# A change to a kernel

A Trainium2 kernel in raw Bass. Each change is traced through the code before it is run; then its result is given, and at the end why.

## The inputs

From the reference program:

~~~python
kernel_name = 'mk_metaformer_d4_conv_nchw256_r4_b13ede'
~~~

The reference program's inputs, by name, type and shape:

~~~text
x: float32 [4, 64, 16, 16]
L0_conv_fc_w: float32 [64, 64]
L0_conv_fc_b: float32 [64]
L0_conv_dist_w: float32 [16, 64]
L0_conv_bn_gamma: float32 [64]
L0_conv_bn_beta: float32 [64]
L0_ffn_router_w: float32 [8, 64]
L0_ffn_w1: float32 [8, 682, 64]
L0_ffn_w2: float32 [8, 64, 682]
L0_ffn_w3: float32 [8, 682, 64]
L1_conv_Wq: float32 [64, 64]
L1_conv_Wk: float32 [16, 64]
L1_conv_Wv: float32 [16, 64]
L1_conv_gamma_q: float32 [64]
L1_conv_beta_q: float32 [64]
L1_conv_gamma_v: float32 [16]
L1_conv_beta_v: float32 [16]
L1_conv_pos_w: float32 [16, 1, 7, 7]
L1_conv_pos_b: float32 [16]
L1_ffn_Wr: float32 [64, 8]
L1_ffn_br: float32 [8]
L1_ffn_W1: float32 [8, 64, 128]
L1_ffn_b1: float32 [8, 128]
L1_ffn_W2: float32 [8, 128, 64]
L1_ffn_b2: float32 [8, 64]
L1_ffn_gamma: float32 [64]
L1_ffn_beta: float32 [64]
L2_conv_w_qkv: float32 [384, 64, 3, 3]
L2_conv_head_scale: float32 [8]
L2_conv_w_out: float32 [64, 128, 1, 1]
L2_conv_gamma: float32 [64]
L2_conv_beta: float32 [64]
L2_ffn_gate_w: float32 [64, 8]
L2_ffn_gate_b: float32 [8]
L2_ffn_w1: float32 [8, 64, 256]
L2_ffn_b1: float32 [8, 256]
L2_ffn_w2: float32 [8, 256, 64]
L2_ffn_b2: float32 [8, 64]
L3_conv_w_l: float32 [32, 64, 3, 3]
L3_conv_s_l: float32 [32]
L3_conv_o_l: float32 [32]
L3_conv_w_r: float32 [32, 64, 3, 3]
L3_conv_s_r: float32 [32]
L3_conv_o_r: float32 [32]
L3_conv_w_t: float32 [32, 64, 3, 3]
L3_conv_s_t: float32 [32]
L3_conv_o_t: float32 [32]
L3_conv_w_b: float32 [32, 64, 3, 3]
L3_conv_s_b: float32 [32]
L3_conv_o_b: float32 [32]
L3_conv_w2: float32 [64, 32, 3, 3]
L3_conv_s2: float32 [64]
L3_conv_o2: float32 [64]
L3_conv_w1: float32 [64, 64, 1, 1]
L3_conv_s1: float32 [64]
L3_conv_o1: float32 [64]
L3_ffn_W_gat: float32 [64, 16]
L3_ffn_att_src: float32 [4, 4]
L3_ffn_att_dst: float32 [4, 4]
L3_ffn_b_gat: float32 [16]
L3_ffn_ln_gamma: float32 [16]
L3_ffn_ln_beta: float32 [16]
L3_ffn_W1: float32 [4, 64, 128]
L3_ffn_b1: float32 [4, 128]
L3_ffn_W2: float32 [4, 128, 64]
L3_ffn_b2: float32 [4, 64]
L3_ffn_edge_index: int32 [2, 262144]
~~~

## The kernel

This version passes the check below. Parts that the changes do not touch are left out, as marked.

~~~python
from contextlib import ExitStack
import numpy as np
import concourse.bass as bass
from concourse import mybir
F32 = mybir.dt.float32
F32R = mybir.dt.float32r
F16 = mybir.dt.float16
I32 = mybir.dt.int32
ALU = mybir.AluOpType
ACT = mybir.ActivationFunctionType
AX = mybir.AxisListType
P = 128
C = 64
B, HH, WW = 4, 16, 16
N = HH * WW
T = B * N
NB = T // P
HALF = 512
BIG = 1.0e30
class Chain:
    def __init__(self, sem):
        self.sem, self.n, self.base = sem, 0, 0
# ... lines 23 to 26 left out
    def go_on(self, ins):
        ins.then_inc(self.sem, 1)
        self.n += 1
# ... lines 30 to 33 left out
        self.nc, self.ctx, self.sems, self.norms, self.backs, self.pads = nc, ctx, {}, 0, 0, 0
        self.dve_step = Chain(self.sem("dve_step"))
        self.act_step = Chain(self.sem("act_step"))
        sb = lambda name, shape: ctx.enter_context(nc.sbuf_tensor(name, shape, F32))
        self.X = sb("X", [P, NB, C])
# ... lines 39 to 44 left out
        self.Y2 = sb("Y2", [P, HALF])
        self.ident = sb("ident", [P, P])
        self.PS = ctx.enter_context(nc.psum_tensor("PS", [P, 8, HALF], F32))
    def sem(self, name):
        if name not in self.sems:
            self.sems[name] = self.nc.alloc_semaphore(name)
        return self.sems[name]
    def retire(self):
        kept = ("dve_step", "act_step", "norm_", "y_", "padded_zero", "early_", "l3k_")
        done = [n for n in self.sems if not n.startswith(kept)]
        self.nc.clear_and_free_semaphores([self.sems.pop(n) for n in done])
        self.nc.all_engine_barrier()
def over(ap, shape):
    return ap.unsqueeze(2).broadcast_to(shape)
def norm_vector(v, m, eps):
    k = m.norms + 1
    do = lambda ins: m.dve_step(v, ins)
    var, dev, rdev = (m.stat[:, j, :] for j in range(1, 4))
    full = [P, NB, C]
# ... lines 64 to 84 left out
        for low in range(2):
# ... lines 86 to 92 left out
        last = t.transpose(m.PS[0:C, j // 4, (j % 4) * P:(j % 4 + 1) * P], m.Xn[:, j, :], m.ident[:])
# ... lines 94 to 96 left out
def back_tensor(t, m, stacked=False):
    t.wait_ge(m.sem("y_ready"), m.backs + 1)
    if stacked:
        for j in range(NB // 2):
            last = t.transpose(m.PS[:, 7, j * P:(j + 1) * P], m.Y2[:, j * P:(j + 1) * P], m.ident[:])
    else:
        for j in range(NB):
            last = t.transpose(m.PS[:, 7, j * C:(j + 1) * C], m.Y[:, j * P:(j + 1) * P], m.ident[0:C, 0:C])
    last.then_inc(m.sem("y_turned"), 1)
# ... lines 106 to 110 left out
def back_vector(v, m, stacked=False):
    y, view = turned_result(m, stacked)
    v.wait_ge(m.sem("y_turned"), m.backs + 1)
    m.dve_step(v, v.tensor_tensor(view(m.X), view(m.X), y, ALU.add))
def batch_stats_vector(v, m, rows, src, stats, agg, eps, gamma, beta, scale, shift, tag):
    do = lambda ins: m.dve_step(v, ins)
# ... lines 117 to 130 left out
    do = lambda ins: m.dve_step(v, ins)
# ... lines 132 to 143 left out
    do = lambda ins: m.dve_step(v, ins)
# ... lines 145 to 149 left out
        do(v.match_replace(out=marked[:, b, 0:wide + 8 - keep], in_to_replace=top8[:, b, :],
                           in_values=p16[:, b, 0:wide + 8 - keep], imm_value=-2 * BIG))
# ... lines 152 to 197 left out
        sb = lambda name, shape: ctx.enter_context(nc.sbuf_tensor("l0c_" + name, shape, F32))
# ... lines 199 to 204 left out
        edge = sb("edge", [P, NB, C + 1])
# ... lines 206 to 209 left out
        sig, lo = sb("sig", [C, T]), sb("lo", [C, T])
        S = lambda name: m.sem("l0c_" + name)
# ... lines 212 to 377 left out
            v.tensor_tensor(m.Y[:], lo[:], sig[:], ALU.mult).then_inc(m.sem("y_ready"), 1)
# ... lines 379 to 382 left out
HP = -(-HID // -(-HID // P))
HT = [(j * HP, min(HP, HID - j * HP)) for j in range(-(-HID // HP))]
RAWS = 2
RING0, HIDS, LAG = 3, 6, 4
class L0Weights:
    def __init__(self, nc, ctx, m):
        sb = lambda name, shape, dt=F32: ctx.enter_context(nc.sbuf_tensor("l0w_" + name, shape, dt))
        self.m = m
        self.hi, self.lo = sb("hi", [2 * C, E0, 2, HID], F32R), sb("lo", [2 * C, E0, 2, HID], F32R)
# ... lines 392 to 395 left out
        sb = lambda name, shape: ctx.enter_context(nc.sbuf_tensor("l0w_" + name, shape, F32))
        self.raw = [sb(f"raw{s}", [2 * C, 2, HID]) for s in range(RAWS)]
        self.w2 = sb("w2", [P, E0, len(HT), C])
    def sem(self, name):
        return self.m.sem("early_" + name)
    def load(self, sp, w):
        S, full, tail = self.sem, HT[:-1], HT[-1]
        sp.wait_ge(S("w2_zero"), 1)
        for e in range(E0):
            if e >= RAWS:
                sp.wait_ge(S("split"), e - RAWS + 1)
            for k, name in enumerate(("l0_w1", "l0_w3")):
                for r in range(2):
                    sp.dma_start(self.raw[e % RAWS][r * C:(r + 1) * C, k, :], w[name][e]).then_inc(S(f"raw{e % RAWS}"), 16)
            sp.dma_start(self.w2[0:HP, e, 0:len(full), :], w["l0_w2"][e, 0:len(full) * HP, :].rearrange("(k p) c -> p k c", p=HP)).then_inc(S(f"w2_{e}"), 16)
            sp.dma_start(self.w2[0:tail[1], e, len(full), :], w["l0_w2"][e, tail[0]:HID, :]).then_inc(S(f"w2_{e}"), 16)
            if e == 0:
                sp.dma_start(self.rw[:], w["l0_rw"]).then_inc(S("rw"), 16)
                sp.dma_start(self.sel[:], w["pick16"].rearrange("r (e p) -> r e p", e=E0)).then_inc(S("rw"), 16)
# ... lines 415 to 419 left out
        S = self.sem
# ... lines 421 to 423 left out
            g.tensor_tensor(hi, raw[:], self.zeros[:].unsqueeze(2).broadcast_to([2 * C, 2, HID]), ALU.add).then_inc(S("hi"), 1)
            g.wait_ge(S("hi"), 2 * e + 1)
            g.tensor_tensor(lo, raw[:], hi, ALU.subtract).then_inc(S("split"), 1)
            w2, high, low = self.w2[0:HP, e], self.w2p[0:HP, e, :, 0:C], self.w2p[0:HP, e, :, C:2 * C]
            g.wait_ge(S(f"w2_{e}"), 32)
            g.tensor_tensor(high, w2, self.zeros[0:HP, 0:1].unsqueeze(2).broadcast_to([HP, len(HT), C]), ALU.add).then_inc(S("hi"), 1)
            g.wait_ge(S("hi"), 2 * e + 2)
            g.tensor_tensor(low, w2, high, ALU.subtract).then_inc(S("split2"), 1)
def l0_ffn_stage(nc, m, w, ew):
    with ExitStack() as ctx:
        sb = lambda name, shape, dt=F32: ctx.enter_context(nc.sbuf_tensor("l0f_" + name, shape, dt))
        pick = sb("pick", [2 * E0, E0, P], F32R)
        gate_hi, pair = sb("gate_hi", [P, NB, E0], F32R), sb("pair", [P, NB, 2 * E0])
        prob, top8, mark = sb("prob", [P, NB, 16]), sb("top8", [P, NB, 8]), sb("mark", [P, NB, 16])
        mx, gate, gateT = sb("mx", [P, NB]), sb("gate", [P, NB, E0]), sb("gateT", [2 * E0, T], F32R)
        xs = sb("xs", [2 * C, T], F32R)
        silu, hid = sb("silu", [P, RING0, HALF]), sb("hid", [P, HIDS, HALF])
        hid_hi, hid_lo = sb("hid_hi", [P, HIDS, HALF], F32R), sb("hid_lo", [P, HIDS, HALF], F32R)
        ysb, part, acc = sb("ysb", [P, 2, 2, HALF]), sb("part", [P, 2, HALF]), sb("acc", [P, 2, HALF])
        fold = sb("fold", [P, C])
        S = lambda name: m.sem("l0f_" + name)
        NJ = len(HT)
        steps = [(e, h, j) for e in range(E0) for h in range(2) for j in range(NJ)]
# ... lines 447 to 512 left out
            def down(q):
                e, h, j = steps[q]
                k = HT[j][1]
                if h == 0 and j == 0:
                    t.wait_ge(m.sem("early_split2"), e + 1)
                if j == 0 and 2 * e + h >= 2:
                    t.wait_ge(S("ysb"), 2 * e + h - 1)
                t.wait_ge(S("hid_hi"), q + 1)
                for x in (hid_hi, hid_lo):
                    if x is hid_lo:
                        t.wait_ge(*low_count(q))
                    last = t.matmul(m.PS[:, h, :], ew.w2p[0:k, e, j, :], x[0:k, q % HIDS, :],
                                    start=(j == 0 and x is hid_hi), stop=(j == NJ - 1 and x is hid_lo))
                last.then_inc(S("down"), 1)
# ... lines 527 to 533 left out
            t.wait_ge(m.sem("y_ready"), m.backs + 1)
# ... lines 535 to 608 left out
            v.tensor_tensor(xs[C:2 * C, :], m.XT[0:C, :], xs[0:C, :], ALU.subtract).then_inc(S("xs"), 1)
# ... lines 610 to 626 left out
                        v.tensor_tensor(part[:, h, :], ysb[:, at % 2, h, :], m.PS[:, (one, two)[h], :], ALU.mult).then_inc(S("part"), 1)
# ... lines 628 to 650 left out
VG = P // KD
PAD1 = R1 // 2
def l1_conv_stage(nc, m, w):
    with ExitStack() as ctx:
        sb = lambda name, shape, dt=F32: ctx.enter_context(nc.sbuf_tensor("l1c_" + name, shape, dt))
        raw7, raw = sb("raw7", [2 * C, VD]), sb("raw", [2 * C, 7, P])
        hi7, lo7, hi, lo = sb("hi7", [2 * C, VD], F32R), sb("lo7", [2 * C, VD], F32R), sb("hi", [2 * C, 7, P], F32R), sb("lo", [2 * C, 7, P], F32R)
        xs, zeros = sb("xs", [2 * C, T], F32R), sb("zeros", [2 * C, 2])
# ... lines 659 to 661 left out
        pick = sb("pick", [P, HEADS1, 2, C])
# ... lines 663 to 671 left out
        S = lambda name: m.sem("l1c_" + name)
        rows_of = lambda j: VD if j == 0 else P
        bank = lambda j: 2 + 2 * (j % 3)
# ... lines 675 to 702 left out
                g.tensor_tensor(high, whole, nothing.broadcast_to(whole.shape), ALU.add).then_inc(S("hi"), 1)
                g.wait_ge(S("hi"), k + 1)
                g.tensor_tensor(low, whole, high, ALU.subtract).then_inc(S("split"), 1)
# ... lines 706 to 739 left out
        def _(a):
# ... lines 741 to 777 left out
            for g in range(2):
                a.wait_ge(S("pos"), g + 1)
                for b in range(B):
                    a.activation(lam[:, g, b * N:(b + 1) * N], m.PS[:, 2 + 2 * g + b // 2, (b % 2) * N:(b % 2 + 1) * N], ACT.Identity,
                                 bias=lc[:, g, b:b + 1]).then_inc(S("lam"), 1)
        @block.vector
        def _(v):
# ... lines 785 to 787 left out
            v.tensor_tensor(xs[C:2 * C, :], m.XT[0:C, :], xs[0:C, :], ALU.subtract).then_inc(S("xs"), 1)
            v.wait_ge(S("bn"), 48)
            def statistics(j, agg):
# ... lines 791 to 794 left out
                rows = rows_of(j)
                for h in range(2):
                    src = proj[:, j - 1, h * HALF:(h + 1) * HALF] if j else m.PS[0:rows, bank(0) + h, :]
# ... lines 798 to 827 left out
            for j, (h, g) in enumerate([(h, g) for h in range(HEADS1) for g in range(2)]):
                v.wait_ge(S("lam"), B * (g + 1))
                v.wait_ge(S("normed"), 3 + h)
                if j >= 2:
                    v.wait_ge(S("picked"), j - 1)
                v.tensor_tensor(prod[:, j % 2, :], q[:, h, :], lam[:, g, :], ALU.mult).then_inc(S("prod"), 1)
            v.wait_ge(S("picked"), 2 * HEADS1)
            v.tensor_copy(m.Y[:].rearrange("c (k f) -> c k f", k=2), m.PS[0:C, 0:2, :]).then_inc(m.sem("y_ready"), 1)
            back_vector(v, m)
    m.norms += 1
# ... lines 838 to 844 stand in the diff
        raw, b1 = sb("raw", [2 * C, E1, F1]), sb("b1", [F1, E1])
        hi, lo = sb("hi", [2 * C, E1, F1], F32R), sb("lo", [2 * C, E1, F1], F32R)
        xs = sb("xs", [2 * C, T], F32R)
        zeros, zero = sb("zeros", [2 * C, 2]), sb("zero", [1, HALF])
        w2, b2 = sb("w2", [F1, E1, C]), sb("b2", [E1, C])
        lnw = sb("lnw", [P, 2, C])
        pickb = sb("pickb", [B, B, P])
        ones = sb("ones", [B, B])
        mean = sb("mean", [C, B])
        rt, mx = sb("rt", [B, 1, 16]), sb("mx", [B, 1])
        cap, capm = sb("cap", [B, E1]), sb("capm", [B, E1])
        top8, mark = sb("top8", [B, 1, 8]), sb("mark", [B, 1, 16])
        gateT, gateW = sb("gateT", [E1, B]), sb("gateW", [P, B, E1])
        w2g = sb("w2g", [F1, B, E1, C])
        hid = sb("hid", [P, 2 * E1, HALF])
# ... lines 860 to 866 stand in the diff
        def _(sp):
            for k in range(2):
                sp.dma_start(raw[k * C:(k + 1) * C, :, :], w["l1_w1"]).then_inc(S("raw"), 16)
# ... lines 870 to 875 stand in the diff
            g.memset(zeros[:], 0.0).then_inc(S("zeros"), 1)
            g.wait_ge(S("zeros"), 1)
            g.wait_ge(S("raw"), 32)
            for k in range(2):
                part = slice(k * E1 // 2, (k + 1) * E1 // 2)
                shape = [2 * C, E1 // 2, F1]
                g.tensor_tensor(hi[:, part, :], raw[:, part, :], zeros[:, 0:1].unsqueeze(2).broadcast_to(shape), ALU.add).then_inc(S("hi"), 1)
                g.wait_ge(S("hi"), k + 1)
                g.tensor_tensor(lo[:, part, :], raw[:, part, :], hi[:, part, :], ALU.subtract).then_inc(S("split"), 1)
        @block.tensor
        def _(t):
# ... lines 887 to 896 stand in the diff
            t.matmul(m.PS[:, 0, :], zero[:, 0:P], zero[:], start=True, stop=False, skip_group_check=True)
            t.wait_ge(S("w"), 16 * nw)
# ... lines 899 to 904 stand in the diff
            t.transpose(m.PS[0:E1, 4, 0:B], rt[:, 0, 0:E1], m.ident[0:B, 0:B])
# ... lines 906 to 908 left out
            t.wait_ge(S("gateT"), 1)
# ... lines 910 to 916 stand in the diff
                t.wait_ge(S("hid"), j + 1)
                for s in range(2):
                    t.matmul(m.PS[h * C:(h + 1) * C, 0, s * N:(s + 1) * N], w2g[:, 2 * h + s, e, :], hid[:, j, s * N:(s + 1) * N],
                             start=False, stop=False, skip_group_check=True)
            t.matmul(m.PS[:, 0, :], zero[:, 0:P], zero[:], start=False, stop=True, skip_group_check=True).then_inc(S("down"), 1)
            back_tensor(t, m, stacked=True)
        @block.scalar
        def _(a):
# ... lines 925 to 931 stand in the diff
            softmax_scalar(a, m, rt[:, :, 0:E1], "l1f", 1)
# ... lines 933 to 936 left out
            a.copy(gateT[:], m.PS[0:E1, 4, 0:B]).then_inc(S("gateT"), 1)
# ... lines 938 to 941 left out
            a.wait_ge(S("down"), 1)
            for s in range(2):
                ins = a.activation(m.Y2[:, s * N:(s + 1) * N], m.PS[:, 0, s * N:(s + 1) * N], ACT.Identity, bias=b2g[:, s:s + 1])
                ins.then_inc(m.sem("y_ready"), 1) if s else m.act_step(a, ins)
# ... lines 946 to 948 left out
        def _(v):
# ... lines 950 to 956 left out
            v.tensor_tensor(xs[C:2 * C, :], m.XT[0:C, :], xs[0:C, :], ALU.subtract).then_inc(S("xs"), 1)
# ... lines 958 to 972 left out
            v.tensor_tensor(rt[:, 0, 0:E1], rt[:, 0, 0:E1], mx[:].broadcast_to([B, E1]), ALU.subtract).then_inc(S("less_top"), 1)
# ... lines 974 to 977 left out
            v.tensor_scalar(rt[:, 0, 0:E1], rt[:, 0, 0:E1], mx[:, 0:1], None, ALU.mult).then_inc(S("gate"), 1)
            v.wait_ge(S("gate_wide"), 1)
            do(v.tensor_copy(gateW[:].rearrange("p b e -> p (b e)"), m.PS[:, 5, 0:B * E1]))
# ... lines 981 to 986 stand in the diff
            turned, view = turned_result(m, True)
            do(v.tensor_tensor(view(R), view(m.Xn), turned, ALU.add))
# ... lines 989 to 1004 left out
PADH, PADW = HH + 2, WW + 2
# ... lines 1006 to 1012 stand in the diff
        hs, parity = sb("hs", [P, HEADS2]), sb("parity", [P, 2])
# ... lines 1014 to 1017 left out
        ones, smooth = sb("ones", [P, QUAD]), sb("smooth", [P, 1])
# ... lines 1019 to 1023 left out
        row, sign = sb("row", [P, 4]), sb("sign", [P, 2, 2])
        root, root_hi, root_b = sb("root", [P, 2, T]), sb("root_hi", [P, 2, T], F32R), sb("root_b", [P, 2, T])
# ... lines 1026 to 1032 stand in the diff
        quads = [(p, b) for p in range(2) for b in range(B)]
# ... lines 1034 to 1040 left out
        def _(sp):
            for dst, src in ((hs, "l2_hs"), (dis, "dis"), (parity, "parity"), (wqkv, "l2_wqkv"), (bn, "l2_bn")):
                sp.dma_start(dst[:], w[src]).then_inc(S("w_first" if src in ("l2_hs", "dis", "parity") else "w"), 16)
            for p in range(2):
                for r in range(4):
                    g = head_of(r, p)
                    rows = slice(QUAD * r, QUAD * (r + 1))
                    sp.dma_start(same[:, p, rows], w["head"][:, g, 0:QUAD]).then_inc(S("w"), 16)
# ... lines 1049 to 1161 left out
        def _(a):
# ... lines 1163 to 1206 left out
            for h in range(2):
                ins = a.activation(m.Y[:, h * HALF:(h + 1) * HALF], m.PS[0:C, 4 + h, :], ACT.Relu, bias=aff[0:C, 1:2], scale=aff[0:C, 0:1])
                ins.then_inc(m.sem("y_ready"), 1) if h else m.act_step(a, ins)
        @block.vector
        def _(v):
            do = lambda ins: m.dve_step(v, ins)
            v.memset(ones[:], 1.0).then_inc(S("ones"), 1)
            v.memset(smooth[:], 1e-4).then_inc(S("ones"), 1)
# ... lines 1215 to 1225 left out
            for x in range(2):
                high = (row[:, 0:2], row[:, 0:3:2])[x]
                low = (row[:, 2:4], row[:, 1:4:2])[x]
# ... lines 1229 to 1234 stand in the diff
                x, p = roots[c]
# ... lines 1236 to 1256 left out
            def attention(u):
# ... lines 1258 to 1262 left out
                v.tensor_tensor(att[:, u % R], wgt[:, u % W], m.PS[:, 2 * a:2 * a + 2, :], ALU.mult).then_inc(S("att"), 1)
# ... lines 1264 to 1267 left out
            for k in range(len(quads)):
# ... lines 1269 to 1275 stand in the diff
                               bn[0:C, 0:1], bn[0:C, 1:2], aff[0:C, 0:1], aff[0:C, 1:2], "l2c_bn")
            back_vector(v, m)
# ... lines 1278 to 1280 left out
E2, F2 = 8, 256
CAP2 = float(-(-T * 5 // (4 * E2)))
FLT_MAX = float(np.finfo(np.float32).max)
def l2_ffn_stage(nc, m, w, codes):
    with ExitStack() as ctx:
        sb = lambda name, shape, dt=F32: ctx.enter_context(nc.sbuf_tensor("l2f_" + name, shape, dt))
        gw = sb("gw", [C + 1, E2])
        raw, w2, b1, b2 = sb("raw", [2 * C, E2, F2]), sb("w2", [P, E2, 2, C]), sb("b1", [P, E2, 2]), sb("b2", [E2, C])
        hi, lo = sb("hi", [2 * C, E2, F2], F32R), sb("lo", [2 * C, E2, F2], F32R)
# ... lines 1290 to 1317 stand in the diff
                g.tensor_tensor(hi[:, e, :], raw[:, e, :], zeros[:, 0:1].broadcast_to([2 * C, F2]), ALU.add).then_inc(S("hi"), 1)
                g.wait_ge(S("hi"), e + 1)
                g.tensor_tensor(lo[:, e, :], raw[:, e, :], hi[:, e, :], ALU.subtract).then_inc(S("split"), 1)
# ... lines 1321 to 1438 stand in the diff
SEGS = 8
SEGW = T // SEGS
KB = SEGW // P
AGO = 4 // KB
T_BITS = T.bit_length() - 1
CODES = SEGW * T
NO_EDGE = -float(1 << 24)
LAST = float(1 << 25)
REST, FEW = 16, 8
ENDS, ROUNDS = 32, 2
# ... lines 1449 to 1454 stand in the diff
        self.m = m
        self.code, self.key = sb("code", [P, PER]), sb("key", [P, PER])
        self.rest, self.ends = sb("rest", [P, REST, 8]), sb("ends", [P, ROUNDS, ENDS, 8])
        self.first = sb("first", [P, SEGS, 8])
        self.num, self.part, self.place = sb("num", [P, SEGS, 8], I32), sb("part", [P, 2, SEGS, 8], I32), sb("place", [P, 2, SEGS, 8])
        self.most, self.over = sb("most", [P, 2]), sb("over", [P, 3])
# ... lines 1461 to 1469 stand in the diff
        self.spread = ctx.enter_context(nc.sbuf_tensor("l3k_spread", [P, SEGS, REST * 8], F32))
    def sem(self, name):
        return self.m.sem("l3k_" + name)
    def load(self, sp, w):
        for j in range(2):
            sp.dma_start(self.edge[:, j, :], w["edges"][j].rearrange("(p n) -> p n", p=P)).then_inc(self.sem("w"), 16)
    def code_vector(self, v):
        S, do, go, edge, code, key = self.sem, lambda ins: self.m.dve_step(v, ins), self.m.dve_step.go_on, self.edge, self.code, self.key
        v.wait_ge(S("w"), 32)
        do(v.tensor_scalar(key[:], edge[:, 1, :], float(T), 1.0, ALU.mult, ALU.add))
        do(v.scalar_tensor_tensor(out=code[:], in0=edge[:, 0, :], scalar=float(T - 1), in1=key[:], op0=ALU.min, op1=ALU.add))
        do(v.tensor_scalar(key[:], edge[:, 0, :], float(T - 1), LAST, ALU.is_ge, ALU.mult))
        do(v.tensor_tensor(key[:], code[:], key[:], ALU.subtract))
    def rest_vector(self, v):
        do, go, key = lambda ins: self.m.dve_step(v, ins), self.m.dve_step.go_on, self.key
        kept = self.kept[:]
        do(v.scalar_tensor_tensor(out=kept, in0=key[:], scalar=float(SEGS * CODES), in1=key[:], op0=ALU.is_le, op1=ALU.mult))
        for g in range(REST):
            go(v.max(self.rest[:, g, :], kept[:, g * (PER // REST):(g + 1) * (PER // REST)]))
        do(v.scalar_tensor_tensor(out=key[:], in0=key[:], scalar=float(SEGS * CODES) - LAST, in1=self.code[:], op0=ALU.is_le, op1=ALU.mult))
# ... lines 1490 to 1502 stand in the diff
        do, flat = lambda ins: self.m.dve_step(v, ins), self.ends[:].rearrange("p r g k -> p (r g k)")
        do(v.tensor_reduce(self.over[:, 1:2], self.ends[:, ROUNDS - 1, :, 7:8], AX.XY, ALU.max))
        do(v.tensor_scalar(self.slot[:], flat, 1.0 / T, -1.0, ALU.mult, ALU.add))
# ... lines 1506 to 1530 stand in the diff
        do(v.tensor_scalar(self.key[:], self.code[:], float(SEGS * CODES), 0.0, ALU.is_le, ALU.add, accum_out=self.most[:, 0:1]))
        do(v.scalar_tensor_tensor(out=self.spread[:], in0=self.spread[:], scalar=float(CODES), in1=self.spread[:], op0=ALU.is_le, op1=ALU.mult))
        for s in range(SEGS):
            go(v.max(self.first[:, s, :], self.spread[:, s, :]))
        v.wait_ge(m.dve_step.sem, m.dve_step.n)
        do(v.tensor_reduce(self.over[:, 2:3], self.first[:, :, 7:8], AX.XY, ALU.max))
        do(v.tensor_reduce(self.most[:, 1:2], self.over[:], AX.X, ALU.max))
        v.tensor_scalar(self.most[:, 1:2], self.most[:, 1:2], 0.0, None, ALU.is_gt).then_inc(S("most"), 1)
        self.split_vector(v, self.first[:], slice(0, SEGS))
    def split_vector(self, v, values, s):
        do, go = lambda ins: self.m.dve_step(v, ins), self.m.dve_step.go_on
# ... lines 1542 to 1546 left out
        S, m = self.sem, self.m
# ... lines 1548 to 1555 left out
        S, do, m, top, rounds = self.sem, lambda ins: self.m.dve_step(v, ins), self.m, self.top, self.rounds
# ... lines 1557 to 1564 left out
def l3_conv(nc, m, w, codes):
    with ExitStack() as ctx:
        sb = lambda name, shape: ctx.enter_context(nc.sbuf_tensor("l3c_" + name, shape, F32))
        w4, w2, w1 = sb("w4", [P, len(PAIRS), P]), sb("w2", [P, 9, C]), sb("w1", [C, C])
# ... lines 1569 to 1573 left out
        S = lambda name: m.sem("l3c_" + name)
# ... lines 1575 to 1645 left out
            v.tensor_scalar(m.Y[:], m.Y[:], 0.0, None, ALU.max).then_inc(m.sem("y_ready"), 1)
# ... lines 1647 to 1652 left out
        sb = lambda name, shape, dt=F32: ctx.enter_context(nc.sbuf_tensor("l3e_" + name, shape, dt))
# ... lines 1654 to 1657 left out
        S = lambda name: m.sem("l3e_" + name)
# ... lines 1659 to 1669 left out
            v.tensor_copy(ident16[:], m.ident[:]).then_inc(S("const"), 1)
# ... lines 1671 to 1711 left out
            def mask(g):
                v.wait_ge(S("turned"), NB * (g + 1))
                do(v.tensor_scalar(count[:, 4 * g:4 * g + 4, :], count[:, 4 * g:4 * g + 4, :], 0.0, -BIG, ALU.is_equal, ALU.mult))
# ... lines 1715 to 1797 left out
        count = outer.enter_context(nc.sbuf_tensor("l3_count", [P, NB, T], F32))
# ... lines 1799 to 1806 left out
def l3_attend(nc, m, w, ctx, codes, count, countT, wg, vecs):
# ... lines 1808 to 1953 left out
    def _(v):
# ... lines 1955 to 2020 left out
        full = [P, NB, HF3]
# ... lines 2022 to 2040 left out
        v.tensor_tensor(score[:, :, 0:E3], score[:, :, 0:E3], over(mx[:], [P, NB, E3]), ALU.subtract).then_inc(S("less_max"), 1)
# ... lines 2042 to 2048 left out
        for e in range(E3):
# ... lines 2050 to 2056 stand in the diff
        load_stage(nc, m, w)
        with ExitStack() as early:
            ew = L0Weights(nc, early, m)
            l0_conv_stage(nc, m, w, ew)
# ... lines 2061 to 2073 stand in the diff
def tap_pairs(taps):
# ... lines 2075 to 2081 left out
def layout(i):
# ... lines 2083 to 2110 left out
    pick = np.zeros((VG, KD, HEADS1, 2, HEADS1, 2, VG), f)
# ... lines 2112 to 2134 left out
    rows = np.arange(P) // D2
# ... lines 2136 to 2141 left out
    w["l2_gw"] = np.concatenate([a["L2_ffn_gate_w"], a["L2_ffn_gate_b"][None]], 0)
    w["l2_w1"] = a["L2_ffn_w1"].transpose(1, 0, 2)
# ... lines 2144 to 2149 stand in the diff
    w["l3_w1"] = a["L3_conv_w1"].reshape(C, C).T
# ... lines 2151 to 2173 left out
~~~

## The check

Each version is built for the chip and then run in the instruction-level simulator with its race detector on. The run must end, and the outputs must be finite and agree with the reference within bounds. A version can fail by a data race, a semaphore race, a deadlock, NaN or inf, wrong values, a read of memory that it has not written, or a refusal by the build. The simulator fills memory that was never written with NaN and refuses most reads of bytes that still belong to an earlier tile.

## Change 1, to the kernel above

~~~diff
--- before.py
+++ after.py
@@ -838,7 +838,7 @@
     m.backs += 1
 E1, F1 = 8, 128
 CAP1 = float(-(-T * 5 // (4 * E1)))
-def l1_ffn_stage(nc, m, w):
+def l1_ffn_stage(nc, m, w, codes):
     with ExitStack() as ctx:
         sb = lambda name, shape, dt=F32: ctx.enter_context(nc.sbuf_tensor("l1f_" + name, shape, dt))
         wr, br = sb("wr", [C, E1]), sb("br", [B, E1])
@@ -860,7 +860,9 @@
         b2g = sb("b2g", [2 * C, B // 2])
         R = sb("R", [P, NB, C])
         S = lambda name: m.sem("l1f_" + name)
+        codes.packing(nc, ctx)
         nw = 8
+        bank = lambda j: (2, 3, 1, 7)[j % 4]
         steps = [(h, e) for e in range(E1) for h in range(2)]
         block = ctx.enter_context(nc.Block())
         @block.sync
@@ -870,6 +872,7 @@
             for dst, src in ((wr, "l1_wr"), (br, "l1_br"), (b1, "l1_b1"), (w2, "l1_w2"), (b2, "l1_b2"),
                              (lnw, "l1_ln"), (pickb, "pick4"), (ones, "ones4")):
                 sp.dma_start(dst[:], w[src]).then_inc(S("w"), 16)
+            codes.load(sp, w)
         @block.gpsimd
         def _(g):
             g.memset(zero[:], 0.0).then_inc(S("zero"), 1)
@@ -887,10 +890,10 @@
             def up(j):
                 h, e = steps[j]
                 t.wait_ge(S("split"), e // (E1 // 2) + 1)
-                if j >= 2:
-                    t.wait_ge(S("hid"), j - 1)
+                if j >= 4:
+                    t.wait_ge(S("hid"), j - 3)
                 for part in (hi, lo):
-                    last = t.matmul(m.PS[:, 2 + j % 2, :], part[:, e, :], xs[:, h * HALF:(h + 1) * HALF], start=(part is hi), stop=(part is lo))
+                    last = t.matmul(m.PS[:, bank(j), :], part[:, e, :], xs[:, h * HALF:(h + 1) * HALF], start=(part is hi), stop=(part is lo))
                 last.then_inc(S("up"), 1)
             norm_tensor(t, m)
             t.wait_ge(S("zero"), 1)
@@ -899,6 +902,8 @@
             t.wait_ge(S("mean"), 1)
             t.matmul(m.PS[0:B, 4, 0:E1], mean[:], wr[:], start=True, stop=True).then_inc(S("logits"), 1)
             t.wait_ge(S("xs"), 2)
+            for j in range(4):
+                up(j)
             t.wait_ge(S("soft"), 1)
             t.matmul(m.PS[0:B, 4, 0:E1], ones[:], rt[:, 0, 0:E1], start=True, stop=True).then_inc(S("load"), 1)
             t.wait_ge(S("gate"), 1)
@@ -910,7 +915,7 @@
             for h in range(2):
                 last = t.matmul(m.PS[h * C:(h + 1) * C, 6, 0:B // 2], b2[:], gateT[:, 2 * h:2 * h + 2], start=True, stop=True)
             last.then_inc(S("b2g"), 1)
-            for j in range(len(steps)):
+            for j in range(4, len(steps)):
                 up(j)
             t.wait_ge(S("w2g"), 1)
             for j, (h, e) in enumerate(steps):
@@ -925,7 +930,7 @@
             def gelu(j):
                 h, e = steps[j]
                 a.wait_ge(S("up"), j + 1)
-                a.activation(hid[:, j, :], m.PS[:, 2 + j % 2, :], ACT.Gelu, bias=b1[:, e:e + 1]).then_inc(S("hid"), 1)
+                a.activation(hid[:, j, :], m.PS[:, bank(j), :], ACT.Gelu, bias=b1[:, e:e + 1]).then_inc(S("hid"), 1)
             norm_scalar(a, m)
             a.wait_ge(m.sem("norm_xt"), 2 * m.norms + 2)
             a.copy(xs[0:C, :], m.XT[0:C, :]).then_inc(S("xs"), 1)
@@ -981,6 +986,7 @@
             for b in range(B):
                 ins = v.tensor_tensor(w2g[:, b], w2[:], over(gateW[:, b, :], [F1, E1, C]), ALU.mult)
                 ins.then_inc(S("w2g"), 1) if b == B - 1 else do(ins)
+            codes.code_vector(v)
             v.wait_ge(m.sem("y_turned"), m.backs + 1)
             mean8, var8, dev8, rdev8 = (m.stat[:, j, :] for j in range(4))
             full = [P, NB, C]
@@ -1006,7 +1012,7 @@
 TAPS = [(dy, dx) for dy in range(3) for dx in range(3)]
 PAIRS = [(dy, dx) for dy in (0, 2) for dx in range(3)]
 QUAD = 32
-def l2_conv_stage(nc, m, w):
+def l2_conv_stage(nc, m, w, codes):
     with ExitStack() as ctx:
         sb = lambda name, shape, dt=F32: ctx.enter_context(nc.sbuf_tensor("l2c_" + name, shape, dt))
         wqkv, wo, bn = sb("wqkv", [P, len(PAIRS), 3, P]), sb("wo", [P, 2, C]), sb("bn", [P, 2])
@@ -1026,7 +1032,8 @@
         norms = [sb("kn", [P, 2, T], F32R), sb("qn", [P, 2, T], F32R)]
         R, W = 4, 2
         den, wgt, att = sb("den", [P, R, 2, 2 * N]), sb("wgt", [P, W, 2, 2 * N]), sb("att", [P, R, 2, 2 * N])
-        o = sb("o", [P, 2, T])
+        codes.kept = att[:].rearrange("p r z n -> p (r z n)")[:, 0:PER]
+        o = root_b
         stats, agg, aff = sb("stats", [P, 2, 6]), sb("agg", [P, 8]), sb("aff", [P, 2])
         S = lambda name: m.sem("l2c_" + name)
         nw = 6 + 16
@@ -1229,6 +1236,8 @@
                 do(v.tensor_tensor(sign[:, x, 1:2], low[:, 0:1], low[:, 1:2], ALU.add))
                 do(v.tensor_tensor(sign[:, x, 0:1], high[:, 0:1], high[:, 1:2], ALU.add))
                 do(v.tensor_tensor(sign[:, x, 0:1], sign[:, x, 0:1], sign[:, x, 1:2], ALU.subtract))
+            codes.rest_vector(v)
+            codes.ends_vector(v, range(ENDS), 0)
             v.wait_ge(S("z"), 1)
             v.reciprocal(rz[:].rearrange("p z n -> p (z n)"), m.PS[:, 5, :]).then_inc(S("rz"), 1)
             def split_rows(c):
@@ -1269,7 +1278,9 @@
                 attention(2 * k)
                 if k:
                     result(k - 1)
+                codes.next_vector(v, range(4 * k, 4 * k + 4))
                 attention(2 * k + 1)
+                codes.ends_vector(v, range(4 * k, 4 * k + 4), 1)
             result(len(quads) - 1)
             v.wait_ge(S("out"), 2)
             batch_stats_vector(v, m, C, [m.PS[0:C, 4, :], m.PS[0:C, 5, :]], stats, agg, 1e-5,
@@ -1290,28 +1301,41 @@
         xs = sb("xs", [2 * C, T], F32R)
         zeros = sb("zeros", [2 * C, 2])
         prob, top8, mark = sb("prob", [P, NB, 16]), sb("top8", [P, NB, 8]), sb("mark", [P, NB, 16])
-        mx, oh, chosen = sb("mx", [P, NB]), sb("oh", [P, NB, E2]), sb("chosen", [P, NB, E2], I32)
-        prb, kept = sb("prb", [P, NB]), sb("kept", [P, NB])
-        ohT, one, count = sb("ohT", [E2, T]), sb("one", [E2, T]), sb("count", [E2, T])
-        hid = sb("hid", [P, 4, HALF])
-        y, flag = sb("y", [P, NB, C]), sb("flag", [P, NB, C], I32)
-        fill = sb("fill", [P, 3, NB, C])
+        mx, picked = sb("mx", [P, NB]), sb("picked", [P, NB, E2])
+        pick = sb("pick", [E2, E2, C], F16)
+        probT, ohT16 = sb("probT", [E2, T]), sb("ohT16", [E2, T], F16)
+        ohT, one, count, ones = sb("ohT", [E2, T]), sb("one", [E2, T]), sb("count", [E2, T]), sb("ones", [E2, C])
+        R = 6
+        hid = sb("hid", [P, R, HALF])
+        wide = sb("wide", [P, E2, HALF])
+        flag, fill = sb("flag", [P, HALF], I32), sb("fill", [P, 4])
         S = lambda name: m.sem("l2f_" + name)
-        steps = [(e, h, j) for e in range(E2) for h in range(2) for j in range(2)]
-        blocks = lambda bank: m.PS[:, bank, :].rearrange("p (n c) -> p n c", n=NB)
-        full = [P, NB, C]
+        steps = [(e, j, h) for e in range(E2) for j in range(2) for h in range(2)]
+        pairs = len(steps) // 2
+        LAG = 2
+        rows = lambda h: slice(h * C, (h + 1) * C)
+        half = lambda h: slice(h * HALF, (h + 1) * HALF)
+        y = m.Y2
+        mask_after = {2 * max(e + 4, 5) + 1: (0, 1) if e < 2 else (e,) for e in range(E2)}
         codes.whole(nc, ctx)
+        digits = [(x, d) for x in range(2) for d in range(FINE)]
         block = ctx.enter_context(nc.Block())
         @block.sync
         def _(sp):
+            for dst, src in ((gw, "l2_gw"), (b1, "l2_b1")):
+                sp.dma_start(dst[:], w[src]).then_inc(S("w_first"), 16)
             for r in range(2):
                 sp.dma_start(raw[r * C:(r + 1) * C, :, :], w["l2_w1"]).then_inc(S("raw"), 16)
-            for dst, src in ((gw, "l2_gw"), (b1, "l2_b1"), (w2, "l2_w2"), (b2, "l2_b2")):
+            for dst, src in ((w2, "l2_w2"), (b2, "l2_b2"), (pick, "pick_expert")):
                 sp.dma_start(dst[:], w[src]).then_inc(S("w"), 16)
-            codes.load(sp, w)
         @block.gpsimd
         def _(g):
             g.memset(zeros[:], 0.0).then_inc(S("zeros"), 1)
+            g.memset(y[:], 0.0).then_inc(S("const"), 1)
+            g.memset(one[:], 1.0).then_inc(S("const"), 1)
+            g.memset(ones[:], 1.0).then_inc(S("const"), 1)
+            for j, x in enumerate((0.0, 10000.0, -10000.0)):
+                g.memset(fill[:, j:j + 1], x).then_inc(S("const"), 1)
             g.wait_ge(S("zeros"), 1)
             g.wait_ge(S("raw"), 32)
             for e in range(E2):
@@ -1321,118 +1345,132 @@
         @block.tensor
         def _(t):
             norm_tensor(t, m)
-            t.wait_ge(S("w"), 64)
+            t.wait_ge(S("w_first"), 32)
             for j in range(NB):
                 last = t.matmul(m.PS[:, 0, j * E2:(j + 1) * E2], m.XT[:, j * P:(j + 1) * P], gw[:], start=True, stop=True)
             last.then_inc(S("logits"), 1)
-            def up(q):
-                e, h, j = steps[q]
-                if h == 0 and j == 0:
-                    t.wait_ge(S("split"), e + 1)
-                if q >= 4:
-                    t.wait_ge(S("hid"), q - 3)
-                for part in (hi, lo):
-                    last = t.matmul(m.PS[:, 2 + q % 4, :], part[:, e, j * P:(j + 1) * P], xs[:, h * HALF:(h + 1) * HALF],
-                                    start=(part is hi), stop=(part is lo))
-                last.then_inc(S("up"), 1)
-            def down(q):
-                e, h, j = steps[q]
-                if h == 0 and j == 0 and e >= 2:
+            def ups(p):
+                for q in (2 * p, 2 * p + 1):
+                    e, j, h = steps[q]
+                    if j == 0 and h == 0:
+                        t.wait_ge(S("split"), e + 1)
+                    if q >= 3:
+                        t.wait_ge(S("hid"), q - 2)
+                    for part in (hi, lo):
+                        last = t.matmul(m.PS[:, 2 + q % 3, :], part[:, e, j * P:(j + 1) * P], xs[:, half(h)],
+                                        start=(part is hi), stop=(part is lo))
+                    last.then_inc(S("up"), 1)
+            def downs(p):
+                e, j = steps[2 * p][0:2]
+                if j == 0 and e >= 2:
                     t.wait_ge(S("y"), e - 1)
-                t.wait_ge(S("hid"), q + 1)
-                for k in range(NB // 2):
-                    last = t.matmul(blocks(6 + e % 2)[:, 4 * h + k, :], hid[:, q % 4, k * P:(k + 1) * P], w2[:, e, j, :],
-                                    start=(h == 0 and j == 0 and k == 0), stop=(h == 1 and j == 1 and k == NB // 2 - 1), skip_group_check=True)
+                t.wait_ge(S("hid"), 2 * p + 2)
+                for h in range(2):
+                    last = t.matmul(m.PS[rows(h), 6 + e % 2, :], w2[:, e, j, :], hid[:, (2 * p + h) % R, :],
+                                    start=(j == 0), stop=(j == 1), skip_group_check=True, tile_position=(0, h * C))
                 last.then_inc(S("down"), 1)
+            def mask(e):
+                if e >= 2:
+                    t.wait_ge(S("wide"), e - 1)
+                for h in range(2):
+                    last = t.matmul(m.PS[rows(h), e % 2, :], pick[:, e, :], ohT16[:, half(h)], start=True, stop=True, tile_position=(0, h * C))
+                last.then_inc(S("mask"), 1)
             t.wait_ge(S("xs"), 2)
-            up(0)
-            up(1)
-            for q in range(len(steps)):
-                if q + 2 < len(steps):
-                    up(q + 2)
-                down(q)
-                if q == 9:
-                    t.wait_ge(S("oh"), 1)
+            t.wait_ge(S("w"), 48)
+            share = EVERY // 8
+            for p in range(pairs):
+                ups(p)
+                if p >= LAG:
+                    downs(p - LAG)
+                if p == 4:
+                    t.wait_ge(S("picked"), 1)
                     for j in range(NB):
-                        last = t.transpose(m.PS[0:E2, j // 4, (j % 4) * P:(j % 4 + 1) * P], oh[:, j, :], m.ident[:])
-                    last.then_inc(S("oh_turned"), 1)
-                if q == 21:
-                    t.wait_ge(S("keptT"), 1)
-                    t.wait_ge(S("ohT"), 1)
-                    for j in range(NB):
-                        t.matmul(blocks(0)[:, j, :], ohT[:, j * P:(j + 1) * P], b2[:], start=True, stop=True)
-                    for j in range(NB):
-                        last = t.transpose(m.PS[:, 1, j * E2:(j + 1) * E2], count[:, j * P:(j + 1) * P], m.ident[0:E2, 0:E2])
-                    last.then_inc(S("kept_turned"), 1)
-            t.wait_ge(S("y"), E2 - 1)
-            codes.hist_tensor(t)
+                        last = t.transpose(m.PS[0:E2, j // 4, (j % 4) * P:(j % 4 + 1) * P], picked[:, j, :], m.ident[:])
+                    last.then_inc(S("turned"), 1)
+                if p == 5:
+                    t.wait_ge(S("probT"), 1)
+                    t.wait_ge(S("ohT16"), 1)
+                    mask(0)
+                    mask(1)
+                if 2 <= p - 4 < E2:
+                    mask(p - 4)
+                if p >= 8:
+                    codes.hist_tensor(t, range((p - 8) * share, (p - 7) * share))
+            downs(pairs - 2)
+            downs(pairs - 1)
+            t.wait_ge(S("hid"), len(steps))
+            t.wait_ge(S("kept"), 1)
+            for h in range(2):
+                t.matmul(m.PS[rows(h), 2, :], b2[:], ohT[:, half(h)], start=True, stop=True, tile_position=(0, h * C))
+            for h in range(2):
+                last = t.matmul(m.PS[rows(h), 3, :], ones[:], count[:, half(h)], start=True, stop=True, tile_position=(0, h * C))
+            last.then_inc(S("scale"), 1)
+            back_tensor(t, m, stacked=True)
         @block.scalar
         def _(a):
             norm_scalar(a, m)
             a.wait_ge(m.sem("norm_xt"), 2 * m.norms + 2)
             a.copy(xs[0:C, :], m.XT[0:C, :]).then_inc(S("xs"), 1)
             softmax_scalar(a, m, prob[:, :, 0:E2], "l2f", 1)
-            a.wait_ge(S("w"), 64)
-            for q, (e, h, j) in enumerate(steps):
+            a.wait_ge(S("w_first"), 32)
+            for q, (e, j, h) in enumerate(steps):
                 a.wait_ge(S("up"), q + 1)
-                if q >= 4:
-                    a.wait_ge(S("down"), q - 3)
-                a.activation(hid[:, q % 4, :], m.PS[:, 2 + q % 4, :], ACT.Relu, bias=b1[:, e, j:j + 1]).then_inc(S("hid"), 1)
-                if q == 12:
-                    a.wait_ge(S("oh_turned"), 1)
-                    a.wait_ge(S("keptT"), 1)
-                    a.copy(ohT[:].rearrange("e (k f) -> e k f", k=2), m.PS[0:E2, 0:2, :]).then_inc(S("ohT"), 1)
+                if q >= R:
+                    a.wait_ge(S("down"), (q - R) // 2 + 1)
+                a.activation(hid[:, q % R, :], m.PS[:, 2 + q % 3, :], ACT.Relu, bias=b1[:, e, j:j + 1]).then_inc(S("hid"), 1)
+                if q == 8:
+                    a.wait_ge(S("turned"), 1)
+                    a.copy(probT[:].rearrange("e (k f) -> e k f", k=2), m.PS[0:E2, 0:2, :]).then_inc(S("probT"), 1)
+                for e in mask_after.get(q, ()):
+                    a.wait_ge(S("mask"), e + 1)
+                    a.copy(wide[:, e, :], m.PS[:, e % 2, :]).then_inc(S("wide"), 1)
         @block.vector
         def _(v):
             do = lambda ins: m.dve_step(v, ins)
             norm_vector(v, m, 1e-5)
+            codes.digits_vector(v)
             v.wait_ge(m.sem("norm_xt"), 2 * m.norms + 2)
             v.wait_ge(S("xs"), 1)
             v.tensor_tensor(xs[C:2 * C, :], m.XT[0:C, :], xs[0:C, :], ALU.subtract).then_inc(S("xs"), 1)
+            codes.hot_vector(v, digits[0:12])
             v.wait_ge(S("logits"), 1)
             do(v.tensor_copy(prob[:, :, 0:E2], m.PS[:, 0, 0:NB * E2].rearrange("p (n e) -> p n e", n=NB)))
             softmax_vector(v, m, prob[:, :, 0:E2], P, NB, mx[:], "l2f", 1)
             top_mask_vector(v, m, prob, top8, mark, NB, E2, 1, E2)
-            do(v.tensor_copy(chosen[:], mark[:, :, 0:E2]))
-            v.tensor_copy(oh[:], mark[:, :, 0:E2]).then_inc(S("oh"), 1)
-            do(v.tensor_tensor(mark[:, :, 0:E2], mark[:, :, 0:E2], prob[:, :, 0:E2], ALU.mult))
-            do(v.tensor_reduce(prb[:], mark[:, :, 0:E2], AX.X, ALU.add))
-            do(v.memset(one[:], 1.0))
-            for j, x in enumerate((0.0, 10000.0, -10000.0)):
-                do(v.memset(fill[:, j, :, :], x))
-            do(v.memset(y[:], 0.0))
+            v.tensor_tensor(picked[:], mark[:, :, 0:E2], prob[:, :, 0:E2], ALU.mult).then_inc(S("picked"), 1)
+            codes.hot_vector(v, digits[12:32])
+            v.wait_ge(S("const"), 6)
+            v.wait_ge(S("probT"), 1)
+            v.tensor_scalar(ohT16[:], probT[:], 0.0, None, ALU.is_gt).then_inc(S("ohT16"), 1)
+            codes.hot_vector(v, digits[32:44])
+            def select(e):
+                v.wait_ge(S("down"), 2 * e + 2)
+                v.wait_ge(S("wide"), e + 1)
+                v.copy_predicated(y[:], wide[:, e, :].bitcast(I32), m.PS[:, 6 + e % 2, :]).then_inc(S("y"), 1)
+                v.wait_ge(S("y"), e + 1)
             for e in range(E2):
-                v.wait_ge(S("down"), 4 * e + 4)
-                v.copy_predicated(y[:], chosen[:, :, e:e + 1].broadcast_to(full), blocks(6 + e % 2)).then_inc(S("y"), 1)
-                v.wait_ge(S("y"), e + 1)
+                if e == E2 - 1:
+                    codes.folded_vector(v)
+                select(e)
+                if e < 2:
+                    codes.hot_vector(v, digits[44 + 10 * e:54 + 10 * e])
                 if e == 2:
-                    v.wait_ge(S("oh_turned"), 1)
-                    do(v.tensor_tensor_scan(count[:], one[:], m.PS[0:E2, 0:2, :].rearrange("e k f -> e (k f)"), 0.0, ALU.mult, ALU.add))
-                    do(v.tensor_scalar(count[:], count[:], CAP2, None, ALU.is_le))
-                    v.tensor_tensor(count[:], count[:], m.PS[0:E2, 0:2, :].rearrange("e k f -> e (k f)"), ALU.mult).then_inc(S("keptT"), 1)
-                if e == 0:
-                    codes.code_vector(v)
-                if e == 1:
-                    codes.rest_vector(v)
-                if 2 <= e < 2 + ROUNDS:
-                    codes.ends_vector(v, e - 2)
-                if e == 4:
-                    codes.digits_vector(v)
-                if 5 <= e < 7:
-                    codes.hot_vector(v, e - 5, 0, FINE)
-            v.wait_ge(S("kept_turned"), 1)
-            do(v.tensor_reduce(kept[:], m.PS[:, 1, 0:NB * E2].rearrange("p (n e) -> p n e", n=NB), AX.X, ALU.add))
-            do(v.tensor_tensor(prb[:], prb[:], kept[:], ALU.mult))
-            do(v.tensor_tensor(y[:], y[:], blocks(0), ALU.add))
-            do(v.tensor_tensor(y[:], y[:], over(prb[:], full), ALU.mult))
+                    do(v.tensor_scalar(ohT[:], probT[:], 0.0, None, ALU.is_gt))
+                    do(v.tensor_tensor_scan(count[:], one[:], ohT[:], 0.0, ALU.mult, ALU.add))
+                    v.scalar_tensor_tensor(out=count[:], in0=count[:], scalar=CAP2, in1=probT[:], op0=ALU.is_le, op1=ALU.mult).then_inc(S("kept"), 1)
+            v.wait_ge(S("scale"), 1)
+            do(v.tensor_tensor(y[:], y[:], m.PS[:, 2, :], ALU.add))
+            do(v.tensor_tensor(y[:], y[:], m.PS[:, 3, :], ALU.mult))
             for j, (x, op) in enumerate(((None, None), (FLT_MAX, ALU.is_gt), (-FLT_MAX, ALU.is_lt))):
                 if op is None:
                     do(v.tensor_tensor(flag[:], y[:], y[:], ALU.not_equal))
                 else:
                     do(v.tensor_scalar(flag[:], y[:], x, None, op))
-                do(v.copy_predicated(y[:], flag[:], fill[:, j, :, :]))
-            do(v.tensor_tensor(m.X[:], m.X[:], y[:], ALU.add))
+                ins = v.copy_predicated(y[:], flag[:], fill[:, j:j + 1].broadcast_to([P, HALF]))
+                do(ins) if j < 2 else ins.then_inc(m.sem("y_ready"), 1)
+            back_vector(v, m, stacked=True)
     m.norms += 1
+    m.backs += 1
 MID = 32
 EDGES = 262144
 PER = EDGES // P
@@ -1449,6 +1487,8 @@
 SLOTS = ENDS * ROUNDS * 8
 FINE = 32
 SHARE = 4
+EVERY = SLOTS // SHARE
+HIST_BANK = 5
 class Codes:
     def __init__(self, nc, ctx, m):
         sb = lambda name, shape, dt=F32: ctx.enter_context(nc.sbuf_tensor("l3k_" + name, shape, dt))
@@ -1461,9 +1501,10 @@
         self.top, self.rounds = sb("top", [1, 2]), sb("rounds", [1, 2], I32)
         self.diag, self.red, self.hist = sb("diag", [P, FINE, SHARE]), sb("red", [P, FINE]), sb("hist", [P, NB])
         self.ind, self.fold = sb("ind", [P, SHARE]), sb("fold", [P, FINE])
+    def packing(self, nc, ctx):
+        self.edge = ctx.enter_context(nc.sbuf_tensor("l3k_edge", [P, 2, PER], I32))
     def whole(self, nc, ctx):
         sb = lambda name, shape, dt: ctx.enter_context(nc.sbuf_tensor("l3k_" + name, shape, dt))
-        self.edge, self.kept = sb("edge", [P, 2, PER], I32), sb("kept", [P, PER], F32)
         self.slot, self.digit, self.digit16 = sb("slot", [P, SLOTS], I32), sb("digit", [P, 2, SLOTS], I32), sb("digit16", [P, 2, SLOTS], F16)
         self.hot = sb("hot", [P, 2, FINE, SLOTS], F16)
     def narrow(self, nc, ctx):
@@ -1490,13 +1531,14 @@
         do(v.tensor_reduce(self.over[:, 0:1], self.rest[:, :, 7:8], AX.XY, ALU.max))
     def group(self, g):
         return self.key[:, g * (PER // ENDS):(g + 1) * (PER // ENDS)]
-    def ends_vector(self, v, r):
+    def next_vector(self, v, groups):
         step = self.m.dve_step
-        if r:
-            for g in range(ENDS):
-                step.go_on(v.match_replace(out=self.group(g), in_to_replace=self.ends[:, r - 1, g, :], in_values=self.group(g), imm_value=NO_EDGE))
-            v.wait_ge(step.sem, step.n)
-        for g in range(ENDS):
+        for g in groups:
+            step.go_on(v.match_replace(out=self.group(g), in_to_replace=self.ends[:, 0, g, :], in_values=self.group(g), imm_value=NO_EDGE))
+        v.wait_ge(step.sem, step.n)
+    def ends_vector(self, v, groups, r):
+        step = self.m.dve_step
+        for g in groups:
             step.go_on(v.max(self.ends[:, r, g, :], self.group(g)))
         v.wait_ge(step.sem, step.n)
     def digits_vector(self, v):
@@ -1506,25 +1548,27 @@
         do(v.tensor_scalar(self.digit[:, 0, :], self.slot[:], FINE.bit_length() - 1, None, ALU.arith_shift_right))
         do(v.tensor_scalar(self.digit[:, 1, :], self.slot[:], FINE - 1, None, ALU.bitwise_and))
         do(v.tensor_copy(self.digit16[:], self.digit[:]))
-    def hot_vector(self, v, x, low, high):
-        for d in range(low, high):
+    def hot_vector(self, v, digits):
+        for x, d in digits:
             v.tensor_scalar(self.hot[:, x, d, :], self.digit16[:, x, :], float(d), None, ALU.is_equal).then_inc(self.sem("hot"), 1)
-    def hist_tensor(self, t):
+    def hist_tensor(self, t, part):
         t.wait_ge(self.sem("hot"), 2 * FINE)
-        every = SLOTS // SHARE
         high, low = (self.hot[:, x].rearrange("p d n -> p (d n)") for x in range(2))
-        for i in range(every):
-            last = t.matmul(self.m.PS[:, 6, 0:P], high[:, i::every], low[:, i::every], start=(i == 0), stop=(i == every - 1))
-        last.then_inc(self.sem("hist"), 1)
-    def first_vector(self, v):
+        for i in part:
+            last = t.matmul(self.m.PS[:, HIST_BANK, 0:P], high[:, i::EVERY], low[:, i::EVERY], start=(i == 0), stop=(i == EVERY - 1), skip_group_check=True)
+        if i == EVERY - 1:
+            last.then_inc(self.sem("hist"), 1)
+    def folded_vector(self, v):
         S, do, go, m = self.sem, lambda ins: self.m.dve_step(v, ins), self.m.dve_step.go_on, self.m
         grid = m.ident[:].rearrange("p (d c) -> p d c", c=SHARE)
         do(v.tensor_reduce(self.ind[:], grid.rearrange("p d c -> p c d"), AX.X, ALU.add))
         do(v.tensor_reduce(self.fold[:], grid, AX.X, ALU.add))
         v.wait_ge(S("hist"), 1)
-        do(v.tensor_tensor(self.diag[:], m.PS[:, 6, 0:P].rearrange("p (d c) -> p d c", c=SHARE),
+        do(v.tensor_tensor(self.diag[:], m.PS[:, HIST_BANK, 0:P].rearrange("p (d c) -> p d c", c=SHARE),
                            self.ind[:].unsqueeze(1).broadcast_to([P, FINE, SHARE]), ALU.mult))
         v.tensor_reduce(self.red[:], self.diag[:], AX.X, ALU.add).then_inc(S("red"), 1)
+    def first_vector(self, v):
+        S, do, go, m = self.sem, lambda ins: self.m.dve_step(v, ins), self.m.dve_step.go_on, self.m
         flat = self.rest[:].rearrange("p g k -> p (g k)")
         for s in range(SEGS):
             go(v.tensor_scalar(self.spread[:, s, :], flat, float(s * CODES), None, ALU.subtract))
@@ -2050,7 +2094,6 @@
             do(v.tensor_tensor(gated(e), expert[:, :, e, :], gate[:, :, e:e + 1].broadcast_to([P, NB, C]), ALU.mult))
         for e in range(E3):
             do(v.tensor_tensor(m.X[:], m.X[:], gated(e), ALU.add))
-STAGES = [l1_conv_stage, l1_ffn_stage, l2_conv_stage]
 def build(nc, w, out):
     with ExitStack() as ctx:
         m = Shared(nc, ctx)
@@ -2061,13 +2104,13 @@
             m.retire()
             l0_ffn_stage(nc, m, w, ew)
             m.retire()
-        for stage in STAGES:
-            stage(nc, m, w)
-            m.retire()
+        l1_conv_stage(nc, m, w)
+        m.retire()
         with ExitStack() as late:
             codes = Codes(nc, late, m)
-            l2_ffn_stage(nc, m, w, codes)
-            m.retire()
+            for stage in (l1_ffn_stage, l2_conv_stage, l2_ffn_stage):
+                stage(nc, m, w, codes)
+                m.retire()
             l3_stage(nc, m, w, codes)
             m.retire()
         store_stage(nc, m, w, out)
@@ -2144,6 +2187,7 @@
     w["l2_b1"] = a["L2_ffn_b1"].reshape(E2, 2, P).transpose(2, 0, 1)
     w["l2_w2"] = a["L2_ffn_w2"].reshape(E2, 2, P, C).transpose(2, 0, 1, 3)
     w["l2_b2"] = a["L2_ffn_b2"]
+    w["pick_expert"] = np.repeat(np.eye(E2, dtype=np.float16), C, axis=1).reshape(E2, E2, C)
     w4 = np.stack([a["L3_conv_w_" + s] for s in "lrtb"]).reshape(P, C, 3, 3)
     w["l3_w4"] = tap_pairs(w4.transpose(2, 3, 1, 0))
     w["l3_w2"] = np.tile(a["L3_conv_w2"].reshape(C, MID, 9).transpose(1, 2, 0), (4, 1, 1))
~~~

### Trace

1. The hunks, in order.
 - `l1_ffn_stage`: takes `codes`, calls `codes.packing` (`l3k_edge`), uses four up banks (2, 3, 1, 7) with `hid` wait `j - 3`, hoists `up(0..3)` before `soft`, adds `codes.load` on SP and `code_vector` on VectorE.
 - `l2_conv_stage`: `codes.kept` aliases `att`, `o` aliases `root_b`; adds `rest_vector`, `ends_vector`, `next_vector`.
 - `l2_ffn_stage`: new tiles `pick`, `probT`, `ohT16`, `wide`, `picked`; `y = m.Y2`; up banks 2–4, down 6/7, mask 0/1, histogram 5; final bias and scale in 2/3; back path through bank 7; `m.backs += 1`.
 - `Codes`: `packing`, split rounds, histogram in parts, `folded_vector`.
 - `build`: `codes` lives from `l1_ffn_stage` on. Inputs: `pick_expert`.

2. L1 banks. `norm_tensor` transposes into banks 0 and 1; `up(2)` overwrites bank 1. Is that copied out? The hoisted ups follow `t.wait_ge(S("xs"), 2)`, and ScalarE's half of `xs` waits for `norm_xt` at `2 * m.norms + 2`, after which `XT` is complete. Closed. Bank 7: `back_tensor` waits for `y_ready`, which follows `down`, itself after every `hid`. Banks 4, 5, 6 and 0 are not in the set.

3. L1 counts. `up(4)` waits hid ≥ 1 (gelu 0, bank 2); `up(15)` waits ≥ 12 (gelu 11, bank 7). Both match `bank(j)`. The first four wait only for `split` (e = 0, 1, so 1), which GpSimd gives from `raw`. ScalarE's gelu loop stands in left-out lines, but the first four ups wait for no `hid`, and PE issues its `logits`, `load` and `b2g` work before `up(4)`, the first that does; no cycle appears.

4. Edge loading. Two DMAs add 16 each to `l3k_w`; `code_vector` waits 32, which needs both in full. `l3k_` is kept by `retire`. `edge` dies with the stage, yet its readers are all `do` steps on the in-order chain, before the closing barrier. `code` and `key` live in `late`.

5. `kept` over `att`: `att` holds 4·2·512 = 4096 floats, `PER` is 2048, so slots 0 and 1. `rest_vector` writes and reads it, then its later `do` steps and the wait at the end of `ends_vector` stand on the same chain before `attention(0)` writes slot 0. No other engine reads `att` until `att` is incremented. Closed, given that `dve_step` waits for its count, as its use throughout implies.

6. Rounds. Round 0 covers 32 groups. For k = 0 groups 0–3, k = 3 groups 12–15, k = 7 groups 28–31: all 32, each `next_vector` ended by a wait before `ends_vector(..., 1)`. Complete before `digits_vector` in the next stage.

7. `o = root_b`. Shapes agree, [P, 2, T] F32. Are all reads of `root_b` ended before `result(0)` writes? The vector loop is `attention(2 * k)`, `result(k - 1)`, `attention(2 * k + 1)`, so the root work on VectorE comes earlier. The lines that read `root_b`, possibly on another engine, are left out; the verdict cannot rest on them.

8. Space. For `l2_conv_stage` the total cannot be formed. For `l2_ffn_stage`, own tiles come to about 85,144 B, `whole` 2048 + 4096 + 2048 + 65,536 = 73,728 B, and `Codes` about 21,300 B: about 180,200 B. The Trainium skill's SBUF page gives about 208 KiB usable, leaving over 32,000 B for the shared tiles, whose printed members are 2–4 KiB each. The stage also lost `edge`, `kept`, the old `fill` and `y`, some 32 KiB against about 28 KiB gained.

9. Up and ScalarE in L2. q = 4e + 2j + h. `ups` at q = 3 waits hid ≥ 1 (q = 0, same bank 2); q = 31 waits ≥ 29 (q = 28, bank 3). ScalarE at q = 6 waits down ≥ 1 (pair 0, slot 0); q = 31 waits ≥ 13 (pair 12 holds q = 25, slot 1). Before `ups(p)` PE has issued p − 2 downs, while activation 2p − 2, which it needs, wants p − 3. No cycle.

10. Turned and mask. At p = 4 PE waits `picked`, whose producer has already read the logits out of bank 0. ScalarE after q = 8 waits `turned`, copies `probT`. At p = 5, `ups(5)` needs hid 9, that is q = 8, issued before ScalarE's wait. Then `probT` and `ohT16` precede `mask(0)` in bank 0. `ohT16` comes from VectorE after `const` ≥ 6: y, one, ones and three fills are six.

11. `mask_after` is {11: (0, 1), 13: 2, 15: 3, …, 23: 7}. `mask(2)` at p = 6 waits wide ≥ 1, copied after q = 11, whose up is pair 5. `mask(7)` at p = 11 waits wide ≥ 6 (e = 5, after q = 19, pair 9). Bank reuse e and e − 2 is thus ordered.

12. Downs and select. `downs(4)` at p = 6 waits y ≥ 1; `select(0)` needs down ≥ 2 and wide ≥ 1, both obtainable at p = 5. `downs(12)` at p = 14 waits y ≥ 5; `select(4)` needs down ≥ 10 (pair 9, issued at p = 11) and wide ≥ 5 (q = 17). `downs(14)` waits y ≥ 6, with `select(5)` ready. No cycle.
 Halves h = 0 and 1 write partitions 0–63 and 64–127. By the PSUM page a starting matmul clears only its bank's written quadrants, so the two open groups do not disturb each other. `tile_position=(0, h * C)` agrees with the output's start partition.

13. Histogram. `EVERY` = 128, share 16; p = 8 does 0–15, p = 15 does 112–127. It waits hot ≥ 64: 12 + 20 + 12 + 10 + 10 = 64, the last after `select(1)`. That needs only down 4 and wide 2, available before p = 8. Does VectorE hold up PE through `folded_vector`? It waits `hist` after `select(6)`, which needs down ≥ 14 (pair 13, issued at p = 15); the last PE need on VectorE, y ≥ 6, is met earlier. Bank 5 has no other user here.

14. Operands of `select`: predicate `wide` viewed as I32 is 0 or the nonzero bits of 1.0; data comes from one PSUM bank; `y` was zeroed by GpSimd and awaited through `const`. `pick[k, e, c]` is 1 where k = e, so the mask is expert e's row broadcast over 64 partitions per half. The add and the multiply by banks 2 and 3 each take one PSUM input.

15. Tail. Banks 2 and 3 are reused after hid ≥ 32. `kept` follows `ohT` and `count`, and carries VectorE's wait for `ones`. `y_ready` rises once, on the last predicated copy, as in `l1_ffn_stage`; `backs` rises too, so later counts agree. `back_tensor` overwrites bank 7 after `select(7)` has read it.

16. `first_vector` no longer touches PSUM; `red`, `fold` and `ind` live in `Codes`, and the `l3k_` semaphores survive `retire`. `rest`, `code` and `key` still hold their data.

17. Weighing: no fault is established. The riskiest access is `o` over `root_b`, whose readers are partly unseen; next is the mask and select interleave, closed by `t.wait_ge(S("wide"), e - 1)` and `v.wait_ge(S("wide"), e + 1)`. The forecast is that the version passes.

Verdict before the run: it passes the check (chance of passing: 77 in 100).

### Result

The version passed the check.

## Why change 1 passed

A near version failed with a data race:

~~~text
PsumBankConflict: PSUM bank conflict (core 0): PE WRITE(PS) and the earlier DVE READ(PS) both use PSUM bank 5, partitions 0-31, and nothing orders them: the earlier instruction is DVE instruction #830 and engine PE is only synchronized with DVE instructions through #827.
Prior Instruction I-5710 : DVE TensorTensor wait:S[l3k_hist]>=1 out=[dt.float32@l3k_diag_set:[[128, 128], [1, 128]]] in=[dt.float32@PS_set+2560:[[4096, 128], [1, 128]], dt.float32@l3k_ind_set:[[4, 128], [0, 32], [1, 4]]] op=AluOpType.mult  update:S[dve_step]++1
[cut]
~~~

From that version to this one:

~~~diff
--- before.py
+++ after.py
@@ -1450,4 +1450,6 @@
                 v.wait_ge(S("y"), e + 1)
             for e in range(E2):
+                if e == E2 - 1:
+                    codes.folded_vector(v)
                 select(e)
                 if e < 2:
@@ -1557,5 +1559,5 @@
         if i == EVERY - 1:
             last.then_inc(self.sem("hist"), 1)
-    def first_vector(self, v):
+    def folded_vector(self, v):
         S, do, go, m = self.sem, lambda ins: self.m.dve_step(v, ins), self.m.dve_step.go_on, self.m
         grid = m.ident[:].rearrange("p (d c) -> p d c", c=SHARE)
@@ -1566,4 +1568,6 @@
                            self.ind[:].unsqueeze(1).broadcast_to([P, FINE, SHARE]), ALU.mult))
         v.tensor_reduce(self.red[:], self.diag[:], AX.X, ALU.add).then_inc(S("red"), 1)
+    def first_vector(self, v):
+        S, do, go, m = self.sem, lambda ins: self.m.dve_step(v, ins), self.m.dve_step.go_on, self.m
         flat = self.rest[:].rearrange("p g k -> p (g k)")
         for s in range(SEGS):
~~~

The place most easily broken is histogram bank 5. PE writes `m.PS[:, HIST_BANK, 0:P]`; VectorE reads it into `diag`. Rule (PSUM skill page, and the message): PE and VectorE must be ordered per bank and quadrant, whatever the addresses.

Here `codes.folded_vector(v)` runs before the last `select(e)`, inside `l2_ffn_stage`. The bank 5 read is a `do` step, so the `red` reduction follows it. The final `copy_predicated` raises `y_ready` later still, and PE passes `t.wait_ge(m.sem("y_ready"), m.backs + 1)` in `back_tensor` before any later work. The barrier in `retire` follows as well. So PE's next use of bank 5 is ordered after the read.

The near version kept the read in `first_vector`, which `l2_ffn_stage` does not call. Its message names that read: DVE #830, waiting on `l3k_hist`, writing `l3k_diag_set` from `PS_set+2560`, which is bank 5. A PE write to bank 5 knew DVE only through #827. That write's instruction is cut from the message and its code is not printed; likely it belongs to the following l3 stage. The two listed movements, the call and the split of `first_vector`, are all that differ.

The kernel before the change also read in `first_vector`, but from bank 6; what protected it there stands in left-out lines. No chip run is shown.

The trace in hindsight. Steps 13 and 16 together touched the deciding point: `folded_vector` sits in this stage and `first_vector` "no longer touches PSUM". Neither said that PE's later reuse of bank 5 is ordered by `y_ready` after the read; step 17 named `o` over `root_b` as riskiest instead. Step 8 is false in "whose printed members are 2–4 KiB each": `X` and `Y2` are 8·64·4 = 512·4 = 2048 B, and `ident` is 128·4 = 512 B. Its sums 85,144 and 73,728 recount correctly. Step 13 is false in "the last PE need on VectorE, y ≥ 6": after that wait PE still waits for `kept`, raised by VectorE at `e == 2`, and in `back_tensor` for `y_ready`, which VectorE raises only after `folded_vector`; no cycle follows, since `hist` and `scale` are issued before that last wait. Step 7 rested on left-out lines; the pass settles that no race was reported on `root_b`, and that the space sufficed. Step 2's left-out norm lines and step 3's left-out gelu loop are settled likewise.

To carry over. When a PSUM result is read in a later stage than the one that made it, check that the next PE write to that bank waits, by semaphore or barrier, on something after the read; moving the read before the stage's last PE handshake provides that here.
